# A change to a kernel

A Trainium2 kernel in Tile for eight cores. Each change is traced through the code before it is run; then its result is given, and at the end why.

## The inputs

From the reference program:

~~~python
kernel_name = 'mk_flamingo_gated_d1_seqx_r2_c4f081'
~~~

The reference program's inputs, by name, type and shape, before any split over the cores:

~~~text
x: bfloat16 [8, 100, 1024]
ctx_512: bfloat16 [8, 722, 256]
g_xattn: bfloat16 [1]
g_ffn: bfloat16 [1]
L0_xattn_Wq: bfloat16 [1024, 1024]
L0_xattn_Wkv_expand: bfloat16 [2048, 256]
L0_xattn_Wout: bfloat16 [1024, 1024]
L0_ffn_w1: bfloat16 [4096, 1024]
L0_ffn_w2: bfloat16 [1024, 4096]
~~~

## The kernel

This version passes the check below.

~~~python
import ml_dtypes
import numpy as np
import concourse.bass as bass
from concourse import mybir
from concourse.replica_groups import get_dma_mask_from_physical, logical_to_physical_core_id
A = mybir.AluOpType
F = mybir.ActivationFunctionType
E = mybir.EngineType
X = mybir.AxisListType.X
BF = mybir.dt.bfloat16
F16 = mybir.dt.float16
F32 = mybir.dt.float32
U16 = mybir.dt.uint16
U32 = mybir.dt.uint32
PAIR = ("core_a", "core_b")
SH = ("core_a", "core_b", "hbm")
GRP = [list(range(8))]
T = 100
EPS = 1e-5
R16 = 1536.0
SYNC = mybir.DependencyInfo(mybir.DependencyClass.Sync, mybir.DependencyReason.DATA)
def input_shard_spec():
    return {
        "x": (PAIR, None, None),
        "ctx_512": (PAIR, None, None),
        "L0_xattn_Wq": ("hbm", None),
        "L0_xattn_Wout": (None, "hbm"),
        "L0_ffn_w1": (SH, None),
    }
def _consts():
    c = np.zeros((128, 324), np.float32)
    c[:, :128] = np.eye(128)
    for o in range(128):
        c[o, 292 + o % 16] = 0.5 * 4.0 ** (o // 16)
        c[o, 308 + o % 16] = -1.5 * 4.0 ** (o // 16)
        c[o, 160 + o // 8] = 4.0 ** (o % 8)
        c[o, 176 + o // 8] = 3 * 4.0 ** (o % 8)
    for t in range(T):
        c[t, 192 + t + 1:292] = -1e30
    return c.astype(ml_dtypes.bfloat16)
def kernel(tc, ins, outs):
    with tc.sbuf_pool(name="sb", bufs=1) as sb, \
         tc.sbuf_pool(name="wk", bufs=2) as wk, \
         tc.psum_pool(name="ps", bufs=1) as ps, \
         tc.manual_schedule(engines={E.PE, E.Activation, E.DVE, E.SP}):
        _body(tc, ins, outs, sb, wk, ps)
def _body(tc, ins, outs, sb, wk, ps):
    nc = tc.nc
    v, s, pe, g = nc.vector, nc.scalar, nc.tensor, nc.gpsimd
    x_d, ctx_d = ins["x"], ins["ctx_512"]
    wq_d, wkv_d, wo_d = ins["L0_xattn_Wq"], ins["L0_xattn_Wkv_expand"], ins["L0_xattn_Wout"]
    w1_d, w2_d = ins["L0_ffn_w1"], ins["L0_ffn_w2"]
    out = outs[0]
    def pbank(name, shape, dt, tag):
        return ps.tile(shape, dt, name=name, tag=tag, bufs={"tr": 2, "acc": 2, "sc": 2, "pw": 1, "sm": 1}[tag])
    def big(name, shape, dt):
        return sb.tile(shape, dt, name=name, tag="big", bufs=16)
    cf = sb.tile([128, 324], BF, name="cf")
    ctab = nc.inline_tensor(_consts(), name="ctab")
    ident = cf[:, 0:128]
    pk1, pk3 = cf[:, 292:308], cf[:, 308:324]
    pr1, pr3 = cf[:, 160:176], cf[:, 176:192]
    mask = cf[0:T, 192:292]
    ct = sb.tile([T, 2, 256], BF, name="ct")
    xt = sb.tile([T, 2, 1024], BF, name="xt")
    gg = sb.tile([128, 2], BF, name="gg")
    wkv = sb.tile([128, 2, 4, 256], BF, name="wkv")
    wkvv = wkv_d.rearrange("(kv h a p) c -> h p kv a c", kv=2, h=2, p=128)
    wq = big("wq", [128, 4, 1024], BF)
    wqv = wq_d.rearrange("(a p) c -> p a c", p=128)
    w1r = big("w1r", [128, 4, 1024], BF)
    w1v = w1_d.rearrange("(a p) c -> p a c", p=128)
    wo = big("wo", [128, 8, 512], BF)
    wov = wo_d.rearrange("(a p) c -> p a c", p=128)
    w2r = big("w2r", [128, 4096], BF)
    w2v = w2_d.rearrange("(k r g) h -> r k g h", k=8, r=8, g=16)
    nc.sync.dma_start(out=cf[:], in_=ctab[:, :])
    nc.sync.dma_start(out=wq[:, 0:1, :], in_=wqv[:, 0:1, :])
    apid = nc.scalar.partition_id()
    pid = nc.sync.partition_id()
    b, ab = pid % 2, apid % 2
    s.dma_start(out=xt[:, 1, :], in_=x_d[bass.ds(1 - ab, 1), :, :].rearrange("a t c -> (a t) c"))
    s.dma_start(out=xt[:, 0, :], in_=x_d[bass.ds(ab, 1), :, :].rearrange("a t c -> (a t) c"))
    s.dma_start(out=ct[:, 0, :], in_=ctx_d[bass.ds(ab, 1), 0:T, :].rearrange("a t c -> (a t) c"))
    s.dma_start(out=ct[:, 1, :], in_=ctx_d[bass.ds(1 - ab, 1), 0:T, :].rearrange("a t c -> (a t) c"))
    nc.sync.dma_start(out=wq[:, 1:2, :], in_=wqv[:, 1:2, :])
    nc.sync.dma_start(out=wq[:, 2:4, :], in_=wqv[:, 2:4, :])
    for kv in range(2):
        nc.sync.dma_start(out=wkv[:, kv], in_=wkvv[bass.ds(b, 1), :, kv].rearrange("h p a c -> (h p) a c"))
    for h in range(2):
        nc.sync.dma_start(out=w1r[:, 2 * h:2 * h + 2, :], in_=w1v[:, 2 * h:2 * h + 2, :])
    for h in range(2):
        nc.sync.dma_start(out=wo[:, 4 * h:4 * h + 4, :], in_=wov[:, 4 * h:4 * h + 4, :])
    g.dma_start(out=gg[:, 0:1], in_=ins["g_xattn"][:].partition_broadcast(128))
    g.dma_start(out=gg[:, 1:2], in_=ins["g_ffn"][:].partition_broadcast(128))
    epst = sb.tile([128, 3], F32, name="epst")
    v.memset(epst[:, 0:1], EPS)
    v.memset(epst[:, 1:2], R16)
    v.memset(epst[:, 2:3], 43690.0)
    onesf = sb.tile([128, 128], F32, name="onesf")
    v.memset(onesf[:], 1.0)
    w127 = sb.tile([128, 128], F32, name="w127")
    v.memset(w127[:], 127.0)
    ones1 = sb.tile([128, 512], BF, name="ones1")
    v.memset(ones1[:], 1.0)
    def warm(n, tag="sc"):
        w = pbank("warm", [128, 512], F32, tag)
        for _ in range(n):
            pe.matmul(w[:], lhsT=ones1[:, 0:128], rhs=ones1[:], start=True, stop=True)
    warm(8)
    va = sb.tile([T, 2, 8, 65], BF, name="va")
    v.memset(va[:, :, :, 64:65], 1.0)
    dummy = sb.tile([128, 2], F32, name="dummy")
    s.activation(dummy[:, 0:1], epst[:, 0:1], F.Sqrt)
    wqT = big("wqT", [128, 8, 512], BF)
    def wq_part(o, tag):
        p = pbank("p_q", [128, 8, 128], BF, tag)
        for kt in range(8):
            pe.transpose(p[:, kt, :], wq[:, o, 128 * kt:128 * kt + 128], ident)
        return p
    st1 = sb.tile([T, 2, 2, 6], F32, name="st1")
    mv1 = sb.tile([T, 2, 2], F32, name="mv1")
    r1 = sb.tile([T, 2], F32, name="r1")
    xn = sb.tile([T, 2, 1024], BF, name="xn")
    def ln_stats(i, h):
        v.bn_stats(st1[:, i, h, :], xt[:, i, 512 * h:512 * h + 512])
        if h:
            v.bn_aggr(mv1[:, i, :], st1[:, i])
            s.activation(r1[:, i:i + 1], mv1[:, i, 1:2], F.Sqrt, bias=epst[0:T, 0:1])
    def ln_apply(i):
        v.reciprocal(r1[:, i:i + 1], r1[:, i:i + 1])
        v.tensor_scalar(xn[:, i], xt[:, i], mv1[:, i, 0:1], r1[:, i:i + 1], op0=A.subtract, op1=A.mult)
    xnT = sb.tile([128, 8, 2, T], BF, name="xnT")
    def xn_t(i):
        p = pbank("p_xn", [128, 8, T], BF, "sc")
        for kt in range(8):
            pe.transpose(p[:, kt, :], xn[:, i, 128 * kt:128 * kt + 128], ident[0:T, 0:T])
        return p
    pq = [wq_part(0, "tr"), wq_part(1, "tr")]
    s.copy(wqT[:, :, 0:128], pq[0][:])
    ln_stats(1, 0)
    ln_stats(1, 1)
    s.copy(wqT[:, :, 128:256], pq[1][:])
    pq = wq_part(2, "acc")
    ln_stats(0, 0)
    ln_apply(1)
    ln_stats(0, 1)
    s.copy(wqT[:, :, 256:384], pq[:])
    px1 = xn_t(1)
    v.tensor_copy(xnT[:, :, 1, :], px1[:])
    pq = wq_part(3, "acc")
    s.copy(wqT[:, :, 384:512], pq[:])
    ln_apply(0)
    def abs_part(w, absw, i, n=1):
        c = slice(1024 * i, 1024 * i + 1024 * n)
        return v.tensor_scalar(absw[:, c].bitcast(U16), w[:, c].bitcast(U16), 0x7FFF, None, op0=A.bitwise_and)
    def abs_sum(acc, absw, pa, i, n=1):
        for k in range(8 * i, 8 * i + 8 * n):
            pe.matmul(pa[:], lhsT=absw[:, 128 * k:128 * k + 128], rhs=ones1[:, 0:1], start=k == 0, stop=k == 31)
        if i + n == 4:
            v.tensor_copy(acc[:], pa[:])
    def new_acc(name):
        return sb.tile([128, 1], F32, name="acc_" + name), pbank("pa_" + name, [128, 1], F32, "sm")
    def send_sums(acc, name):
        allp = sb.tile([128, 8], F32, name="allp_" + name)
        with tc.collective(replica_groups=GRP, shared_outs=[allp[:]], sems=1, stream="m" + name) as cc:
            inc = cc.remote_dma_broadcast_einops(allp[:], acc[:], remote_sem=cc.sems[0], repeat="R p f -> S p (R f)")
            cc.wait_inc(cc.sems[0], inc, acquire=[allp[:]])
        return allp
    def mean_sum(allp, name, tag="sm"):
        tot = sb.tile([128, 1], F32, name="tot_" + name)
        v.tensor_reduce(tot[:], allp[:], axis=X, op=A.add)
        pm = pbank("pm_" + name, [128, 1], F32, tag)
        pe.matmul(pm[:], lhsT=onesf[:], rhs=tot[:], start=True, stop=True)
        return pm
    def mean_end(pm, name):
        half = sb.tile([128, 2], F32, name="half_" + name)
        v.tensor_scalar(half[:, 0:1], pm[:], 0.5 / (4096 * 1024), 0.5 * EPS, op0=A.mult, op1=A.max)
        v.tensor_scalar(half[:, 1:2], half[:, 0:1], -1.0, None, op0=A.mult)
        return half
    def code(w, half, p, n, i):
        c = slice(1024 * (i // 2), 1024 * (i // 2) + 1024)
        if i % 2 == 0:
            v.tensor_scalar(p[:, c], w[:, c], half[:, 0:1], None, op0=A.is_gt)
        else:
            v.tensor_scalar(n[:, c], w[:, c], half[:, 1:2], None, op0=A.is_lt)
    def gather_words(mine, name):
        allw = big("allw_" + name, [128, 8, 512], U16)
        with tc.collective(replica_groups=GRP, shared_outs=[allw[:]], sems=1, stream="w" + name) as cc:
            inc = cc.remote_dma_broadcast_einops(allw[:], mine[:], remote_sem=cc.sems[0], repeat="R p f -> S p R f")
            cc.wait_inc(cc.sems[0], inc, acquire=[allw[:]])
        return allw
    w1f = w1r[:].rearrange("p a c -> p (a c)")
    p1, n1 = big("p1", [128, 4096], BF), big("n1", [128, 4096], BF)
    p2, n2 = big("p2", [128, 4096], BF), big("n2", [128, 4096], BF)
    def pack1(a, pw):
        for kt in range(8):
            c0 = a * 1024 + kt * 128
            pe.matmul(pw[:, kt, a, :], lhsT=p1[:, c0:c0 + 128], rhs=pr1, start=True, stop=False)
            pe.matmul(pw[:, kt, a, :], lhsT=n1[:, c0:c0 + 128], rhs=pr3, start=False, stop=True)
    def pack2(j, pw):
        for k in range(8):
            c0 = 1024 * j + 128 * k
            pe.matmul(pw[:, k, j, :], lhsT=p2[:, c0:c0 + 128], rhs=pk1, start=True, stop=False)
            pe.matmul(pw[:, k, j, :], lhsT=n2[:, c0:c0 + 128], rhs=pk3, start=False, stop=True)
    wkvT = sb.tile([128, 2, 2, 4, 128], BF, name="wkvT")
    def wkv_part(kv):
        p = pbank("p_kv", [128, 2, 4, 128], BF, "pw" if kv else "tr")
        for kt in range(2):
            for o in range(4):
                pe.transpose(p[:, kt, o, :], wkv[:, kv, o, 128 * kt:128 * kt + 128], ident)
        return p
    px0 = xn_t(0)
    v.tensor_copy(xnT[:, :, 0, :], px0[:])
    ctT = sb.tile([128, 2, 2, T], BF, name="ctT")
    p = pbank("p_ct", [128, 2, 2, T], BF, "sm")
    for i in range(2):
        for kt in range(2):
            pe.transpose(p[:, kt, i, :], ct[:, i, 128 * kt:128 * kt + 128], ident[0:T, 0:T])
    v.tensor_copy(ctT[:], p[:])
    pk = wkv_part(0)
    s.copy(wkvT[:, 0], pk[:])
    xnf = xnT[:].rearrange("p k i t -> p k (i t)")
    qT = sb.tile([128, 4, 2 * T], BF, name="qT")
    def q_part(hh):
        p = pbank("p_qa", [128, 2, 2 * T], F32, "acc")
        for o in range(2):
            for kt in range(8):
                c0 = (2 * hh + o) * 128
                pe.matmul(p[:, o, :], lhsT=wqT[:, kt, c0:c0 + 128], rhs=xnf[:, kt, :], start=kt == 0, stop=kt == 7)
        return p
    kT = sb.tile([128, 4, 2 * T], BF, name="kT")
    ctf = ctT[:].rearrange("p k i t -> p k (i t)")
    def k_part(hh):
        p = pbank("p_k", [128, 2, 2 * T], F32, "tr")
        for o in range(2):
            for kt in range(2):
                pe.matmul(p[:, o, :], lhsT=wkvT[:, 0, kt, 2 * hh + o, :], rhs=ctf[:, kt, :], start=kt == 0, stop=kt == 1)
        return p
    def v_part(i):
        p = pbank("p_v", [T, 512], F32, "acc")
        for kt in range(2):
            pe.matmul(p[:], lhsT=ctT[:, kt, i, :], rhs=wkvT[:, 1, kt].rearrange("p a b -> p (a b)"), start=kt == 0, stop=kt == 1)
        return p
    def v_copy(i, p, on_act):
        dst, src = va[:, i, :, 0:64], p[:].rearrange("p (h d) -> p h d", h=8)
        if on_act:
            s.activation(dst, src, F.Copy, scale=tg[0:T, 0:1])
        else:
            v.tensor_scalar(dst, src, tg[0:T, 0:1], None, op0=A.mult)
    tg = sb.tile([128, 2], F32, name="tg")
    s.activation(tg[:], gg[:], F.Tanh)
    acc1, pa1 = new_acc("w1")
    pq0 = q_part(0)
    abs_part(w1f, p1, 0, 2)
    pv = wkv_part(1)
    s.copy(wkvT[:, 1], pv[:])
    pk0, pk1_ = k_part(0), k_part(1)
    abs_part(w1f, p1, 2)
    v.tensor_copy(qT[:, 0:2, :], pq0[:])
    abs_done = abs_part(w1f, p1, 3)
    pq1 = q_part(1)
    v.tensor_copy(kT[:, 0:2, :], pk0[:])
    s.copy(kT[:, 2:4, :], pk1_[:])
    v.tensor_copy(qT[:, 2:4, :], pq1[:])
    for k in range(8):
        d = nc.sync.dma_start(out=w2r[16 * k:16 * k + 16, :], in_=w2v[bass.ds(pid, 1), k].rearrange("a g h -> (a g) h"))
        if k == 0:
            tc.add_manual_dep(d.ins, abs_done.ins.name, SYNC, reason="w2 behind the w1 sums")
    woT = big("woT", [128, 4, 8, 128], BF)
    woTf = woT[:].rearrange("p o a c -> p o (a c)")
    at = sb.tile([T, 2, 4, 2, 64], BF, name="at")
    atT = sb.tile([128, 4, 2, T], BF, name="atT")
    live = {}
    def wo_part(q, on_act, tag):
        p = pbank("p_o", [128, 2, 4, 128], BF, tag)
        for a in range(2):
            for o in range(4):
                pe.transpose(p[:, a, o, :], wo[:, 2 * q + a, 128 * o:128 * o + 128], ident)
        def copy():
            dst, src = woT[:, :, 2 * q:2 * q + 2, :], p[:].rearrange("p a o c -> p o a c")
            if on_act:
                s.copy(dst, src)
            else:
                v.tensor_copy(dst, src)
        return copy
    def scores(i, par):
        sc = pbank("sc", [T, 4, T], F32, "sc")
        pe.matmul(sc[:], lhsT=ident[0:T, 0:T], rhs=mask.unsqueeze(1).to_broadcast([T, 4, T]), start=True, stop=True)
        lo = 64 * par
        for o in range(4):
            pe.matmul(sc[:, o, :], lhsT=qT[lo:lo + 64, o, T * i:T * i + T], rhs=kT[lo:lo + 64, o, T * i:T * i + T], start=False, stop=True, skip_group_check=True)
        mx = wk.tile([T, 4], F32, name="mx")
        v.tensor_reduce(mx[:], sc[:], axis=X, op=A.max)
        v.tensor_scalar(mx[:], mx[:], -0.125, None, op0=A.mult)
        live[i, par] = sc, mx
    def exps(i, par):
        sc, mx = live[i, par]
        pr = wk.tile([T, 4, T], BF, name="pr")
        for o in range(4):
            s.activation(pr[:, o, :], sc[:, o, :], F.Exp, bias=mx[:, o:o + 1], scale=0.125)
        live[i, par] = pr
    def probs_t(i, par):
        pr = live[i, par]
        ptp = pbank("ptp", [T, 4, T], BF, "tr")
        for o in range(4):
            pe.transpose(ptp[:, o, :], pr[:, o, :], ident[0:T, 0:T])
        pT = wk.tile([T, 4, T], BF, name="pT")
        v.tensor_copy(pT[:], ptp[:])
        live[i, par] = pT
    def attend(i, par):
        pT = live[i, par]
        av = pbank("av", [T, 4, 65], F32, "acc")
        for o in range(4):
            pe.matmul(av[:, o, :], lhsT=pT[:, o, :], rhs=va[:, i, 2 * o + par, :], start=True, stop=True)
        live[i, par] = av
    def norm(i, par):
        av = live[i, par]
        rc = wk.tile([T, 4, 1], F32, name="rc")
        v.reciprocal(rc[:], av[:, :, 64:65])
        v.tensor_tensor(at[:, i, :, par, :], av[:, :, 0:64], rc[:].to_broadcast([T, 4, 64]), op=A.mult)
    def at_t(i, on_act):
        p = pbank("p_at", [128, 4, T], BF, "tr")
        for o in range(4):
            pe.transpose(p[:, o, :], at[:, i, o].rearrange("p a d -> p (a d)"), ident[0:T, 0:T])
        if on_act:
            s.copy(atT[:, :, i, :], p[:])
        else:
            v.tensor_copy(atT[:, :, i, :], p[:])
    w2f = w2r[:]
    snd = sb.tile([T, 1024], BF, name="snd")
    rcv = sb.tile([T, 1024], BF, name="rcv")
    def peer_part(hh):
        p = pbank("p_op", [T, 512], F32, "sc")
        for o in range(4):
            pe.matmul(p[:], lhsT=atT[:, o, 1, :], rhs=woTf[:, o, 512 * hh:512 * hh + 512], start=o == 0, stop=o == 3)
        s.copy(snd[:, 512 * hh:512 * hh + 512], p[:])
    def px_matmul(hh, lhsT, src, **kw):
        pe.matmul(px[hh][:], lhsT=lhsT, rhs=src[:, 512 * hh:512 * hh + 512], **kw)
    w0 = wo_part(0, True, "pw")
    w0()
    scores(1, 0)
    exps(1, 0)
    scores(1, 1)
    exps(1, 1)
    pv1 = v_part(1)
    v_copy(1, pv1, False)
    w1_ = wo_part(1, False, "pw")
    w1_()
    abs_sum(acc1, p1, pa1, 0, 4)
    allp1 = send_sums(acc1, "w1")
    probs_t(1, 0)
    pv0 = v_part(0)
    v_copy(0, pv0, True)
    probs_t(1, 1)
    scores(0, 0)
    exps(0, 0)
    scores(0, 1)
    exps(0, 1)
    warm(2, "pw")
    attend(1, 0)
    attend(1, 1)
    w2_ = wo_part(2, True, "sm")
    w3_ = wo_part(3, True, "pw")
    warm(1, "tr")
    norm(1, 0)
    norm(1, 1)
    abs_part(w2f, p2, 0)
    at_t(1, False)
    w2_()
    w3_()
    probs_t(0, 0)
    abs_part(w2f, p2, 1)
    probs_t(0, 1)
    attend(0, 0)
    pm1 = mean_sum(allp1, "w1", "sc")
    acc2, pa2 = new_acc("w2")
    abs_sum(acc2, p2, pa2, 0, 2)
    attend(0, 1)
    norm(0, 0)
    abs_part(w2f, p2, 2)
    norm(0, 1)
    half1 = mean_end(pm1, "w1")
    abs_part(w2f, p2, 3)
    abs_sum(acc2, p2, pa2, 2)
    peer_part(0)
    at_t(0, False)
    abs_sum(acc2, p2, pa2, 3)
    allp2 = send_sums(acc2, "w2")
    peer_part(1)
    s.activation(dummy[:, 0:1], epst[:, 0:1], F.Sqrt)
    with tc.collective(replica_groups=GRP, shared_outs=[rcv[:]], sems=1, stream="pair", alternate_barrier_sems=True) as cc:
        for arm in tc.SwitchCoreId([E.Pool], n=128):
            base = arm.logical - arm.logical % 8
            peer = logical_to_physical_core_id(base + (arm.logical % 8 ^ 1))
            engines = get_dma_mask_from_physical(int(arm), peer)
            cc.remote_dma(rcv[:], snd[:], remote_sem=cc.sems[0], pid=peer % 8, routing_id=arm.pa.rid, dma_engine_mask=engines)
            cc.wait_inc(cc.sems[0], bin(engines).count("1"), acquire=[rcv[:]])
    px = [pbank("px", [T, 512], F32, "acc") for _ in range(2)]
    for hh in range(2):
        px_matmul(hh, ident[0:T, 0:T], xt[:, 0], start=True, stop=False)
    for i in range(5):
        code(w1f, half1, p1, n1, i)
    for hh in range(2):
        for o in range(4):
            px_matmul(hh, atT[:, o, 0, :], woTf[:, o], start=False, stop=False)
        if hh == 0:
            pm2 = mean_sum(allp2, "w2")
    code(w1f, half1, p1, n1, 5)
    half2 = mean_end(pm2, "w2")
    hb = sb.tile([128, 2], F32, name="hb")
    v.tensor_scalar(hb[:, 0:1].bitcast(U32), half2[:, 0:1].bitcast(U32), 1, None, op0=A.bitwise_or)
    v.tensor_scalar(hb[:, 1:2], hb[:, 0:1], -1.0, None, op0=A.mult)
    def signs2(i):
        c = slice(1024 * (i // 2), 1024 * (i // 2) + 1024)
        dst = (p2, n2)[i % 2]
        s.activation(dst[:, c].rearrange("p (k c) -> p c k", k=8), w2f[:, c].rearrange("p (c k) -> p c k", k=8), F.Sign, bias=hb[:, 1 - i % 2:2 - i % 2])
    for i in range(2):
        signs2(i)
    for i in range(6, 8):
        code(w1f, half1, p1, n1, i)
    pw1 = pbank("pw1", [128, 8, 4, 16], F32, "pw")
    for hh in range(2):
        px_matmul(hh, ident[0:T, 0:T], rcv, start=False, stop=True)
    for a in range(4):
        pack1(a, pw1)
    wd1 = sb.tile([128, 512], U16, name="wd1")
    warm(8)
    st2 = sb.tile([T, 2, 6], F32, name="st2")
    mv2 = sb.tile([T, 2], F32, name="mv2")
    am = sb.tile([T, 8], F32, name="am")
    dd = sb.tile([T, 1025], F32, name="dd")
    x1 = sb.tile([T, 1024], F32, name="x1")
    sd, rr, md, e1, bb, q, a127 = (am[:, i:i + 1] for i in range(7))
    for hh in range(2):
        v.bn_stats(st2[:, hh, :], px[hh][:])
    v.bn_aggr(mv2[:], st2[:])
    s.activation(dd[:, 0:512], px[0][:], F.Identity, bias=mv2[:, 0:1], scale=-1.0)
    s.copy(wd1[:], pw1[:].rearrange("p a b c -> p (a b c)"))
    all1 = gather_words(wd1, "w1")
    s.activation(dd[:, 512:1024], px[1][:], F.Identity, bias=mv2[:, 0:1], scale=-1.0)
    v.tensor_reduce(dd[:, 1024:1025], dd[:, 0:512], axis=X, op=A.max, apply_absolute_value=True)
    v.tensor_reduce(md, dd[:, 512:1025], axis=X, op=A.max, apply_absolute_value=True)
    s.activation(sd, mv2[:, 1:2], F.Sqrt, bias=epst[0:T, 0:1])
    s.activation(dummy[:, 1:2], epst[:, 0:1], F.Gelu)
    signs2(2)
    v.tensor_scalar(e1, sd, EPS, None, op0=A.mult)
    v.tensor_scalar(bb, md, e1, -1.0 / 127.0, op0=A.max, op1=A.mult)
    v.reciprocal(q, bb)
    xq = sb.tile([T, 1024], F16, name="xq")
    xd = sb.tile([T, 1024], BF, name="xd")
    xdT = sb.tile([128, 8, T], BF, name="xdT")
    warm(5)
    pw2 = pbank("pw2", [128, 8, 4, 16], F32, "pw")
    for h in range(2):
        c = slice(512 * h, 512 * h + 512)
        v.tensor_scalar(xq[:, c], dd[:, c], q, R16, op0=A.mult, op1=A.add)
        if h == 0:
            v.reciprocal(rr, sd)
            v.tensor_scalar(a127, bb, rr, -1.0, op0=A.mult, op1=A.mult)
        v.tensor_scalar(xd[:, c], xq[:, c], R16, a127, op0=A.subtract, op1=A.mult)
        p = pbank("p_xd", [128, 4, T], BF, "tr")
        for k in range(4):
            pe.transpose(p[:, k, :], xd[:, 512 * h + 128 * k:512 * h + 128 * k + 128], ident[0:T, 0:T])
        s.copy(xdT[:, 4 * h:4 * h + 4, :], p[:])
        if h == 0:
            pack2(0, pw2)
    warm(1)
    signs2(3)
    w1words = all1[:].rearrange("p r (kt f) -> p kt r f", kt=8)
    dec1 = {}
    def decode1(k, halves=1):
        d = big("dec1", [128, 8, 8, 64], U16)
        n = 8 // halves
        for h in range(halves):
            r = slice(n * h, n * h + n)
            v.tensor_scalar(d[:, :, r], w1words[:, :, r], 14 - 2 * k, 0xC000, op0=A.logical_shift_left, op1=A.bitwise_and)
        dec1[k] = d[:].bitcast(BF).rearrange("p a b c -> p a (b c)")
    gls = [big("gl", [128, 4, 4, T], F32) for _ in range(2)]
    m1 = sb.tile([128, 9, T], F32, name="m1")
    gl7 = sb.tile([128, 2, 4, T], F32, name="gl7")
    pf1 = {}
    def ffn1_gelu(k):
        s.activation(gl(k), pf1[k][:], F.Gelu, scale=half1[:, 0:1])
    def ffn1(k, defer=False):
        p = pbank("p_f1", [128, 4, T], F32, "sc")
        for j in range(4):
            for kt in range(8):
                pe.matmul(p[:, j, :], lhsT=dec1[k][:, kt, 128 * j:128 * j + 128], rhs=xdT[:, kt, :], start=kt == 0, stop=kt == 7)
            if k == 7 and j % 2:
                s.activation(gl7[:, j // 2, 0:2], p[:, j - 1:j + 1], F.Gelu, scale=half1[:, 0:1])
        pf1[k] = p
        if k < 7 and not defer:
            ffn1_gelu(k)
    def gl(k):
        return gls[k // 4][:, k % 4] if k < 7 else gl7[:, :, 0:2]
    def gmax(k):
        v.tensor_reduce(m1[:, k, :], gl(k).rearrange("p a t -> p t a"), axis=X, op=A.max, apply_absolute_value=True)
    dec2 = {}
    def decode2_part(k, a, b):
        v.tensor_scalar(dec2[k][:, a:b], w2words[:, a:b], 14 - 2 * k, 0xC000, op0=A.logical_shift_left, op1=A.bitwise_and)
    def w2_tile(o, kj, dt):
        return dec2[o][:, kj].bitcast(dt).rearrange("p b c -> p (b c)")
    def decode2(k):
        dec2[k] = big("dec2", [128, 32, 8, 16], U16)
        decode2_part(k, 0, 32)
    wd2 = sb.tile([128, 512], U16, name="wd2")
    hr = sb.tile([128, 8, 4, T + 1], F16, name="hr")
    identf = sb.tile([128, 128], F32, name="identf")
    decode1(0, 2)
    signs2(4)
    ffn1(0)
    signs2(5)
    decode1(1)
    decode1(2)
    for k in range(1, 7):
        ffn1(k, k == 3)
        if k < 3:
            signs2(k + 5)
        if k < 4:
            pack2(k, pw2)
        if k == 3:
            s.activation(wd2[:], pw2[:].rearrange("p a b c -> p (a b c)"), F.Identity, bias=epst[:, 2:3])
            all2 = gather_words(wd2, "w2")
            w2words = all2[:].rearrange("p r (kj g) -> p kj r g", g=16)
            ffn1_gelu(3)
        gmax(k - 1)
        if k + 2 < 8:
            decode1(k + 2)
    v.memset(hr[:, :, :, T:T + 1], -R16)
    v.tensor_copy(identf[:], ident)
    v.tensor_reduce(m1[:, 8, :], m1[:, 0:6].rearrange("p k t -> p t k"), axis=X, op=A.max)
    gmax(6)
    v.scalar_tensor_tensor(gl7[:, 0, 2, :], m1[:, 6, :], EPS, m1[:, 8, :], op0=A.max, op1=A.max)
    ffn1(7)
    s.copy(x1[:, 0:512], px[0][:])
    s.copy(x1[:, 512:1024], px[1][:])
    def warm_pw(n):
        w = pbank("warm", [128, 512], F32, "pw")
        for _ in range(n):
            pe.matmul(w[:], lhsT=ones1[:, 0:128], rhs=ones1[:], start=True, stop=True)
    warm_pw(6)
    v.tensor_reduce(gl7[:, 0, 3, :], gl7[:, 0, 0:2].rearrange("p a t -> p t a"), axis=X, op=A.max, apply_absolute_value=True)
    dec2[0] = big("dec2", [128, 32, 8, 16], U16)
    decode2_part(0, 0, 24)
    v.tensor_reduce(m1[:, 7, :], gl7[:].rearrange("p a b t -> p t (a b)")[:, :, 2:6], axis=X, op=A.max, apply_absolute_value=True)
    pm1 = pbank("pm1", [T, 128], F32, "sm")
    pe.transpose(pm1[:], m1[:, 7, :], identf[:])
    am2 = sb.tile([T, 4], F32, name="am2")
    dec2[1] = big("dec2", [128, 32, 8, 16], U16)
    decode2_part(0, 24, 32)
    v.tensor_reduce(am2[:, 0:1], pm1[:], axis=X, op=A.max)
    v.reciprocal(am2[:, 2:3], am2[:, 0:1])
    dg = sb.tile([T, T], F32, name="dg")
    v.tensor_scalar(dg[:], identf[0:T, 0:T], am2[:, 2:3], None, op0=A.mult)
    warm_pw(4)
    psb = pbank("psb", [128, T], F32, "tr")
    pe.matmul(psb[:], lhsT=w127[0:T, :], rhs=dg[:], start=True, stop=True)
    def quant2(k):
        hs = wk.tile([128, 4, T], F32, name="hs", bufs=4)
        if k < 7:
            v.tensor_tensor(hs[:], gl(k), psb[:].unsqueeze(1).to_broadcast([128, 4, T]), op=A.mult)
        else:
            v.tensor_tensor(hs[:].rearrange("p (a b) t -> p a b t", b=2), gl(k), psb[:].unsqueeze(1).unsqueeze(1).to_broadcast([128, 2, 2, T]), op=A.mult)
        s.activation(hr[:, k, :, 0:T], hs[:], F.Identity, bias=epst[:, 1:2])
    fy = sb.tile([T, 1], F32, name="fy")
    res = sb.tile([T, 1024], BF, name="res")
    hq = big("hq", [128, 8, 4, T], BF)
    ogt = [big("og", [T, 8, 512], BF) for _ in range(2)]
    py4 = [pbank("p_f2", [128, T + 1], F32, "acc") for _ in range(2)] + [pbank("p_f2", [128, T + 1], F32, "sc")]
    warm_pw(4)
    decode2_part(1, 0, 18)
    def send_out(cc, sem, c0, n):
        og = ogt[c0 // 512]
        f0 = c0 % 512
        outv = out.rearrange("b t c -> t b c")[:, :, c0:c0 + n]
        for arm in tc.SwitchCoreId([E.Pool, E.SP], n=128):
            rank = arm.logical % 8
            base = arm.logical - rank
            masks = [get_dma_mask_from_physical(logical_to_physical_core_id(base + r), logical_to_physical_core_id(base)) for r in range(8)]
            if rank:
                zero = logical_to_physical_core_id(base)
                cc.remote_dma(og[:, rank, f0:f0 + n], res[:, c0:c0 + n], remote_sem=sem, pid=zero % 8, routing_id=arm.pa.rid, dma_engine_mask=masks[rank])
            else:
                if c0 == 0:
                    cc.wait_entry_barrier(synchronizes=[t[:] for t in ogt])
                cc.wait_inc(sem, sum(bin(m).count("1") for m in masks[1:]), acquire=[og[:, 1:8, f0:f0 + n]])
                nc.sync.dma_start(out=outv[:, 0, :], in_=res[:, c0:c0 + n])
                nc.sync.dma_start(out=outv[:, 1:8, :], in_=og[:, 1:8, f0:f0 + n])
    def finish(os, accs):
        py = pbank("py", [T, len(os), 128], BF, "tr")
        ys = []
        for a in accs:
            yo = wk.tile([128, 1], F32, name="yo", bufs=4)
            yT = wk.tile([128, T], BF, name="yT", bufs=4)
            s.copy(yo[:], a[:, T:T + 1])
            s.activation(yT[:], a[:, 0:T], F.Identity, bias=yo[:])
            ys.append(yT)
        for i in range(len(os)):
            pe.transpose(py[:, i, :], ys[i][:], ident)
        c = slice(128 * os[0], 128 * os[0] + 128 * len(os))
        v.scalar_tensor_tensor(res[:, c], py[:].rearrange("p a b -> p (a b)"), fy[:], x1[:, c], op0=A.mult, op1=A.add)
    quant2(0)
    quant2(1)
    decode2_part(1, 18, 32)
    v.tensor_scalar(am2[:, 1:2], am2[:, 0:1], half2[0:T, 0:1], 1.0 / 127.0, op0=A.mult, op1=A.mult)
    v.tensor_scalar(fy[:], am2[:, 1:2], tg[0:T, 1:2], None, op0=A.mult)
    pieces = [(0, 384), (384, 128), (512, 128), (640, 128), (768, 128), (896, 128)]
    with tc.collective(replica_groups=GRP, shared_outs=[t[:] for t in ogt], sems=len(pieces), stream="out", alternate_barrier_sems=True) as cc:
        for k in range(8):
            if k + 2 < 8:
                quant2(k + 2)
                if k == 1:
                    decode2(2)
            for o, kk in ((0, k), (1, k), (2, k - 3)):
                for j in range(4 if kk >= 0 else 0):
                    kj = 4 * kk + j
                    pe.matmul(py4[o][:], lhsT=w2_tile(o, kj, F16), rhs=hr[:, kk, j, :], start=kj == 0, stop=kj == 31)
        for kj in range(20, 32):
            pe.matmul(py4[2][:], lhsT=w2_tile(2, kj, F16), rhs=hr[:, kj // 4, kj % 4, :], start=False, stop=kj == 31)
        for o in range(3, 6):
            decode2(o)
        pend = (list(range(3)), py4, 0)
        for o in range(3, 8):
            last = o == 7
            a = pbank("p_f2", [T, 128] if last else [128, T + 1], F32, "sm" if o % 2 else "pw")
            for kj in range(32):
                w = w2_tile(o, kj, BF if last else F16)
                if last:
                    pe.matmul(a[:], lhsT=hq[:, kj // 4, kj % 4, :], rhs=w, start=kj == 0, stop=kj == 31)
                else:
                    pe.matmul(a[:], lhsT=w, rhs=hr[:, kj // 4, kj % 4, :], start=kj == 0, stop=kj == 31)
                if kj == 16:
                    finish(pend[0], pend[1])
                    send_out(cc, cc.sems[pend[2]], *pieces[pend[2]])
                    if o + 3 < 8:
                        decode2(o + 3)
                    if o < 7:
                        k = 2 * (o - 3)
                        v.tensor_scalar(hq[:, k:k + 2], hr[:, k:k + 2, :, 0:T], R16, None, op0=A.subtract)
            pend = ([o], [a], o - 2)
        v.scalar_tensor_tensor(res[:, 896:1024], a[:], fy[:], x1[:, 896:1024], op0=A.mult, op1=A.add)
        send_out(cc, cc.sems[5], *pieces[5])
~~~

## The check

Each version is built for the chip and then run in the instruction-level simulator with its race detector on. The run must end, and the outputs must be finite and agree with the reference within bounds. A version can fail by a data race, a semaphore race, a deadlock, NaN or inf, wrong values, a read of memory that it has not written, or a refusal by the build. The simulator fills memory that was never written with NaN and refuses most reads of bytes that still belong to an earlier tile. Tile gives a tile its slot at its first write; tiles of one tag take their slots in the order in which the code first writes them, while other ready work may be reordered; a deadlock over slots is found when the kernel is built. The race detector takes semaphore waits and drains, with what follows from them, as order. Queue order serves between TensorE's matmuls and transposes, except in the row-tile case below; on another engine it does not order a compute instruction's write after an earlier compute instruction's read, whatever the distance. It also counts as data races, when nothing orders them, two engines on one PSUM bank and 32-partition quadrant, reads included; two matmuls from different row tiles of one tiling mode into one bank and quadrant; and two Pool instructions in which different Q7 cores both read or both write the same 16 partitions, the cores being counted from each operand's start partition. A wait on an engine's compute instruction covers its earlier compute instructions. Most reads of SBUF or PSUM bytes last written under another tensor's name are refused, padding included.

## Change 1, to the kernel above

~~~diff
--- before.py
+++ after.py
@@ -559,7 +559,7 @@
     def quant2(k):
         hs = wk.tile([128, 4, T], F32, name="hs", bufs=4)
         if k < 7:
-            v.tensor_tensor(hs[:], gl(k), psb[:].unsqueeze(1).to_broadcast([128, 4, T]), op=A.mult)
+            (g if k in (3, 6) else v).tensor_tensor(hs[:], gl(k), psb[:].unsqueeze(1).to_broadcast([128, 4, T]), op=A.mult)
         else:
             v.tensor_tensor(hs[:].rearrange("p (a b) t -> p a b t", b=2), gl(k), psb[:].unsqueeze(1).unsqueeze(1).to_broadcast([128, 2, 2, T]), op=A.mult)
         s.activation(hr[:, k, :, 0:T], hs[:], F.Identity, bias=epst[:, 1:2])
@@ -612,6 +612,8 @@
                 quant2(k + 2)
                 if k == 1:
                     decode2(2)
+            if k in (1, 3):
+                warm_pw(2)
             for o, kk in ((0, k), (1, k), (2, k - 3)):
                 for j in range(4 if kk >= 0 else 0):
                     kj = 4 * kk + j
~~~

### Trace

1. Hunk 1, inside `quant2(k)`: for k = 3 and k = 6 the product of `gl(k)` and the broadcast of `psb` goes to `g` (`nc.gpsimd`) instead of `v`. Buffers touched are `hs` (tag "hs" in `wk`, bufs=4, [128, 4, T] F32), `gls[0][:, 3]` and `gls[1][:, 2]` in SBUF, and `psb` (tag "tr"). Hunk 2, in the out loop: for k = 1 and k = 3, `warm_pw(2)` allocates a "warm" tile of tag "pw" (bufs 1, [128, 512] F32) and issues two matmuls into it.

2. Which calls does hunk 1 alter? `quant2(0)` and `quant2(1)` run before the loop and stay on VectorE. In the loop, `if k + 2 < 8: quant2(k + 2)` gives k=0 -> quant2(2), VectorE. k=1 -> quant2(3), GpSimd. k=4 -> quant2(6), GpSimd. k=5 -> quant2(7), which takes the else branch, VectorE. Both 3 and 6 satisfy `k < 7`, so both changed instructions are really built.

3. Operands of the k=3 call, one by one. Output: `hs = wk.tile([128, 4, T], F32, name="hs", bufs=4)`, and `wk` is `tc.sbuf_pool(name="wk", bufs=2)`, so SBUF, legal for GpSimd. First input: `gl(3)` is `gls[0][:, 3]`, and `gls` comes from `big("gl", ...)`, which is `sb.tile`, so SBUF. It is written by `ffn1_gelu(3)` before the loop. Second input: `psb[:].unsqueeze(1).to_broadcast([128, 4, T])`.

4. Where does `psb` live? The line is `psb = pbank("psb", [128, T], F32, "tr")`, and `pbank` returns `ps.tile(...)`, where `ps` is `tc.psum_pool(name="ps", bufs=1)`. It is written by `pe.matmul(psb[:], lhsT=w127[0:T, :], rhs=dg[:], start=True, stop=True)`, and TensorE writes only PSUM. No copy to SBUF stands between this matmul and `quant2`, and the name is not rebound. So the second operand of a GpSimd instruction is a PSUM address.

5. Can that stand? The Trainium skill's "PSUM — Partial Sum Buffer" says that GpSimd has no PSUM read or write port, and that a GpSimd op with a PSUM operand fails the compiler's verifier. `g` is fixed as `nc.gpsimd`, not the engine-agnostic form, so nothing reroutes the instruction. The broadcast changes the access pattern only, not the memory. The k=6 call with `gl(6)` = `gls[1][:, 2]` has the same fault.

6. Would shape or dtype have been a further fault? Both inputs and the output are F32 with [128, 4, T] = 400 elements per partition, matching. The PSUM operand is the single illegality of hunk 1.

7. Slots of `hs`: four buffers, quant2(0) to quant2(3) take the four, quant2(4) takes the first again after the ScalarE read `s.activation(hr[:, k, :, 0:T], hs[:], ...)` of quant2(0). The change of engine leaves the order of first writes as it was, and Tile makes the cross-engine waits. This closes.

8. Hunk 2: does the "pw" bank free itself? Before the loop the tag was used by `pw2`, last read by the `wd2` activation at k=3 of the ffn1 loop, then by the `warm_pw(6)`, `warm_pw(4)` and `warm_pw(4)` tiles, which only TensorE writes. Inside the loop k=1 and k=3 each take the slot after the previous "warm". The next user is `a = pbank("p_f2", ..., "sm" if o % 2 else "pw")` at o=4, written later on TensorE. No cycle arises, since the warm tiles have no reader.

9. Does the warm matmul harm the open groups? `py4[0]` and `py4[1]` hold partial sums in the two "acc" banks across the k loop, and `py4[2]` in an "sc" bank from its first matmul at k = 3, while `start=True` on "warm" clears bits of its own 2 KiB bank: 512 fp32 fills exactly the "pw" bank. The operands `ones1[:, 0:128]` and `ones1[:]` were written by `v.memset(ones1[:], 1.0)` at the top, and `ones1` has a slot of its own. The sums are untouched.

10. Weighing: the warm-up matmuls are harmless, and `hs` rotation holds. The GpSimd read of `psb` is illegal on every schedule and is met while the kernel is being built, before any simulated run could show a race or a value. The forecast is a refusal by the build at the `quant2(3)` instruction, with `quant2(6)` carrying the same fault.

Verdict before the run: the build refuses it (chance of passing: 2 in 100).

### Result

The version was refused by the build.

~~~text
ValueError: I-1499 (InstTensorTensor): ins[1], tensor 'psb_1458', is in PSUM, which the Pool engine (nc.gpsimd) cannot read or write, and the compiler refuses it. Issue this instruction on nc.vector or nc.scalar, or give it a tensor in SBUF
~~~

## Trying a fix

Steps 3 to 5 found this fault. `ins[1]` of I-1499, tensor `psb_1458`, is the broadcast `psb` that `nc.gpsimd` reads in `quant2(3)`; `quant2(6)` repeats it. A repair must give both Pool products the factors in SBUF, and row 8 of `m1` is already dead there.

~~~diff
--- before.py
+++ after.py
@@ -557,8 +557,10 @@
     psb = pbank("psb", [128, T], F32, "tr")
     pe.matmul(psb[:], lhsT=w127[0:T, :], rhs=dg[:], start=True, stop=True)
+    v.tensor_copy(m1[:, 8, :], psb[:])
     def quant2(k):
         hs = wk.tile([128, 4, T], F32, name="hs", bufs=4)
         if k < 7:
-            (g if k in (3, 6) else v).tensor_tensor(hs[:], gl(k), psb[:].unsqueeze(1).to_broadcast([128, 4, T]), op=A.mult)
+            eng, fac = (g, m1[:, 8, :]) if k in (3, 6) else (v, psb[:])
+            eng.tensor_tensor(hs[:], gl(k), fac.unsqueeze(1).to_broadcast([128, 4, T]), op=A.mult)
         else:
             v.tensor_tensor(hs[:].rearrange("p (a b) t -> p a b t", b=2), gl(k), psb[:].unsqueeze(1).unsqueeze(1).to_broadcast([128, 2, 2, T]), op=A.mult)
~~~

Both Pool products now read and write SBUF only, and the fp32 copy keeps the factors exact. Row 8 of `m1` has its last reader in the `scalar_tensor_tensor` before `ffn1(7)`, so the reuse adds no SBUF bytes in a nearly full memory. The new risk is order: the Pool queue also carries the output collective, and slots of `hs` and `big` now wait for it. Dependencies on `hr` and `res` should keep the products ahead of the sends. Chance of passing: 85 in 100.

The patched version passed the check.

The pass confirms that both Pool products may run once their factors lie in SBUF, and that reusing row 8 of `m1` and the Pool order hold in the check; the patched version was not run on a chip. The patch cures the fault and keeps both hunks. The two Pool products also wait for one VectorE copy. No run tested the `warm_pw(2)` hunk alone.

## Why change 1 failed

The deciding rule is that GpSimd cannot read or write PSUM; the Trainium skill's page "PSUM — Partial Sum Buffer" states it. In the kernel before the change all eight products of `quant2` ran on VectorE, which may take one tensor input from PSUM, and each of them takes only `psb` from there.

On a chip. The build refuses this version, so no program exists and nothing reaches a chip.

The trace in hindsight. The forecast was right, and by the right cause. Steps 4 and 5 decided it, and both hold. Step 10 places the refusal at `quant2(3)`; the message gives no k, so that is likely, not shown. Steps 7 to 9 cleared the `hs` rotation and the `warm_pw(2)` calls. The patched version keeps both and passed the check, which settles those doubts for the check. The trace named no second kind of fault, and the same fault at k = 6 of `quant2` is mended too.

To carry over. When an instruction is moved to `nc.gpsimd`, trace every operand, output and broadcast inputs included, back to its pool, and let none of them lie in PSUM.
